# A change to a kernel

A Trainium2 kernel in raw Bass. Each change is traced through the code before it is run; then its result is given, and at the end why.

## The inputs

The reference program's inputs, by name, type and shape:

~~~text
x: float32 [4, 256, 256]
ctx_512: float32 [4, 256, 64]
g_xattn: float32 [1]
g_ffn: float32 [1]
L0_xattn_W0: float32 [8, 64, 32]
L0_xattn_a_self0: float32 [8, 32]
L0_xattn_a_neigh0: float32 [8, 32]
L0_xattn_b0: float32 [8, 32]
L0_xattn_W1: float32 [8, 256, 32]
L0_xattn_a_self1: float32 [8, 32]
L0_xattn_a_neigh1: float32 [8, 32]
L0_xattn_b1: float32 [8, 32]
L0_ffn_Wg1: float32 [8, 256]
L0_ffn_Wg2: float32 [8, 8]
L0_ffn_Wup: float32 [8, 128, 256]
L0_ffn_bup: float32 [8, 128]
L0_ffn_Wdown: float32 [8, 256, 128]
L0_ffn_bdown: float32 [8, 256]
~~~

## The kernel

This version passes the check below. Parts that the changes do not touch are left out, as marked.

~~~python
from contextlib import ExitStack
import numpy as np
import concourse.bass as bass
from concourse import mybir
ALU = mybir.AluOpType
ACT = mybir.ActivationFunctionType
AX = mybir.AxisListType
F32 = mybir.dt.float32
F32R = mybir.dt.float32r
BF16 = mybir.dt.bfloat16
I32 = mybir.dt.int32
U32 = mybir.dt.uint32
P = 128
B, N, D = 4, 256, 256
FIN = 64
H, FO = 8, 32
E, HE = 8, 128
T = B * N
NT = T // P
C = N // P
STEPS = B * E
PICK_LAG = 8
DOWN_LAG = PICK_LAG + 2
SILU_SLOTS = PICK_LAG + 1
HID_SLOTS = 3
WQ = 4
EQ = E // WQ
EPS = 1e-5
MASK = 1e10
LRELU = 0.2
PK_W0, PK_B0, PK_GATE, PK_BUP, PK_WG1, PK_WG2 = 0, 256, 258, 260, 268, 284
PK = PK_WG2 + E * E
def build(nc, x, ctx_in, ctx_t, small, w1, bias_2, b0_r, b1_r, wup, wdown, bdown_2, check_w, avec, out):
    with ExitStack() as stack:
        def sb(name, shape, dt=F32):
            return stack.enter_context(nc.sbuf_tensor(name, shape, dt))
        def sem(name):
            return stack.enter_context(nc.semaphore(name))
# ... lines 39 to 75 left out
        h1 = sb("h1", [P, B, C, N])
        h1_hi, h1_lo = sb("h1_hi", [P, B, C, N], F32R), sb("h1_lo", [P, B, C, N], F32R)
# ... lines 78 to 117 left out
        def slots(t):
            flat = t.rearrange("p b c n -> p (b c n)") if len(t.shape) == 4 else t.rearrange("p a b -> p (a b)")
            return [flat[:, k * C * N:(k + 1) * C * N].rearrange("p (c n) -> p c n", c=C) for k in range(4)]
        gz, gexp, pr, alpha_t = slots(elu_exp[:])
        sc, sc2, alpha, gh = slots(h1[:])
        feat, fprod, gh_t, spare_slot = slots(out_sb[:])
        mask, a01_bc, a23_bc, b_bc = slots(xn[:])
# ... lines 125 to 136 left out
        bank = stack.enter_context(nc.psum_tensor("bank", [P, 8, 512], F32))
        TURN, ONCE, TWICE, FEAT0, FEAT1 = (2, 0, 2, 0), 4, 5, (6, 7, 6, 7), (1, 3, 6, 7)
        XT, ROUTE, UP, PICK, DOWN = 0, 2, (4, 5), (1, 3), (6, 7)
        x_in = [sem(f"x_in{b}") for b in range(B)]
        ctx_ld, small_ld, w1_ld, bias_ld, wup_ld, wdown_ld, bdown_ld, check_ld = (
            sem(n) for n in ("ctx_ld", "small_ld", "w1_ld", "bias_ld", "wup_ld", "wdown_ld", "bdown_ld", "check_ld"))
        raw_zero, ident_bf_rdy, ident_rdy, pick_raw, pick_rdy, consts_rdy, ones_r_rdy, gates_rdy, bias_zero = (
            sem(n) for n in ("raw_zero", "ident_bf_rdy", "ident_rdy", "pick_raw", "pick_rdy", "consts_rdy", "ones_r_rdy",
                             "gates_rdy", "bias_zero"))
        ctx_hi_rdy, ctx_lo_rdy, w0_hi_rdy, w0_lo_rdy, w1_hi_rdy, w1_lo_rdy, wup_hi_rdy, wup_lo_rdy = (
            sem(n) for n in ("ctx_hi_rdy", "ctx_lo_rdy", "w0_hi_rdy", "w0_lo_rdy", "w1_hi_rdy", "w1_lo_rdy", "wup_hi_rdy",
                             "wup_lo_rdy"))
        wdown_hi_rdy, wdown_lo_rdy, bdown_hi_rdy, bdown_lo_rdy, wg1_hi_rdy, wg1_lo_rdy, bias_hi_rdy, bias_rdy = (
            sem(n) for n in ("wdown_hi_rdy", "wdown_lo_rdy", "bdown_hi_rdy", "bdown_lo_rdy", "wg1_hi_rdy", "wg1_lo_rdy",
                             "bias_hi_rdy", "bias_rdy"))
        top_rdy, onehot_rdy, turn_mm, onehot_t_rdy, once_mm, once_rdy, twice_mm, twice_rdy = (
            sem(n) for n in ("top_rdy", "onehot_rdy", "turn_mm", "onehot_t_rdy", "once_mm", "once_rdy", "twice_mm",
                             "twice_rdy"))
        feat0_mm, neg0_rdy, exp0_rdy, h1_rdy, h1_hi_rdy, h1_lo_rdy = (
            sem(n) for n in ("feat0_mm", "neg0_rdy", "exp0_rdy", "h1_rdy", "h1_hi_rdy", "h1_lo_rdy"))
        feat1_mm, neg1_rdy, exp1_rdy, elu1_rdy, xa_rdy = (
            sem(n) for n in ("feat1_mm", "neg1_rdy", "exp1_rdy", "elu1_rdy", "xa_rdy"))
        peaks_part, peaks_rdy, peaks_all_rdy, check_step, xsq_rdy, flag_step, good_rdy, flag_rdy = (
            sem(n) for n in ("peaks_part", "peaks_rdy", "peaks_all_rdy", "check_step", "xsq_rdy", "flag_step", "good_rdy",
                             "flag_rdy"))
        stat_rdy, mv_rdy, veps_rdy, rstd_rdy, xn_rdy, xt_mm, xt_hi_rdy, xt_lo_rdy = (
            sem(n) for n in ("stat_rdy", "mv_rdy", "veps_rdy", "rstd_rdy", "xn_rdy", "xt_mm", "xt_hi_rdy", "xt_lo_rdy"))
        gate_mm, gate_in_rdy, gate_h_rdy, logit_step, ldiff_rdy, lidx_rdy, lth_rdy, score_step, score_rdy, score_mm, score_t_rdy = (
            sem(n) for n in ("gate_mm", "gate_in_rdy", "gate_h_rdy", "logit_step", "ldiff_rdy", "lidx_rdy", "lth_rdy",
                             "score_step", "score_rdy", "score_mm", "score_t_rdy"))
        up_mm, pick_mm, silu_rdy, hid_rdy, hid_hi_rdy, hid_lo_rdy, down_mm, out_rdy, stored = (
            sem(n) for n in ("up_mm", "pick_mm", "silu_rdy", "hid_rdy", "hid_hi_rdy", "hid_lo_rdy", "down_mm", "out_rdy",
                             "stored"))
        g_bc_ld, g_graph_ld, g_stat, g_mv, g_vec, g_sqrt, g_feat_mm, g_feat, g_diag, g_row_mm, g_max, g_exp = (
            sem(n) for n in ("g_bc_ld", "g_graph_ld", "g_stat", "g_mv", "g_vec", "g_sqrt", "g_feat_mm", "g_feat", "g_diag",
                             "g_row_mm", "g_max", "g_exp"))
        g_alpha, g_alpha_mm, g_alpha_t, g_out_mm, g_z, g_neg, g_zexp, g_h, g_h_mm, g_h_t, g_xa = (
            sem(n) for n in ("g_alpha", "g_alpha_mm", "g_alpha_t", "g_out_mm", "g_z", "g_neg", "g_zexp", "g_h", "g_h_mm",
                             "g_h_t", "g_xa"))
        block = stack.enter_context(nc.Block())
        VEC_HEAD = 5
        VEC_LAYER = 4 + H * VEC_HEAD
        VEC_GRAPH = 6 + 2 * VEC_LAYER
        LOGIT_STEPS = 2 + C
        SCORE_STEPS = 9
        def pair(b):
            return slice(C * b, C * b + C)
        def turned_bank(b):
            return bank[:, TURN[b], 0:N].bitcast(BF16).rearrange("p (c n) -> p c n", c=C)
        def both(k):
            return bank[:, k, :].rearrange("p (c n) -> p c n", c=C)
        def quarter(q):
            return slice(q * EQ * HE, (q + 1) * EQ * HE), slice(q * EQ, (q + 1) * EQ)
        def on_general(eng, body):
            eng.wait_ge(flag_rdy, 1)
            v = eng.value_load(flag[0:1, 0:1])
            with eng.If(v != 0):
                body()
            with eng.Else():
                eng.wait_ge(flag_rdy, 1)
            eng.wait_ge(flag_rdy, 1)
        @block.sync
        def _(sp):
            def load_x(b):
                sp.dma_start(x_sb[:, pair(b), :], x[b].rearrange("(c p) d -> p c d", p=P)).then_inc(x_in[b], 16)
            load_x(0)
            load_x(1)
            sp.dma_start(small_sb[:], small).then_inc(small_ld, 16)
            sp.wait_ge(bias_zero, 1)
            sp.dma_start(bias_sb[0:33:32, :, :], bias_2).then_inc(bias_ld, 16)
            load_x(2)
            load_x(3)
            sp.dma_start(w1_sb[:], w1).then_inc(w1_ld, 16)
            sp.dma_start(wup_sb[:], wup).then_inc(wup_ld, 16)
            sp.dma_start(wdown_sb[:], wdown).then_inc(wdown_ld, 16)
            sp.dma_start(bdown_sb[:], bdown_2).then_inc(bdown_ld, 16)
            sp.dma_start(check_sb[:], check_w).then_inc(check_ld, 16)
            sp.dma_start(a_sb[:], avec.rearrange("k h o -> h k o")).then_inc(check_ld, 16)
            def store(run):
                for b in range(B):
                    sp.wait_ge(out_rdy, NT * run + C * (b + 1))
                    sp.dma_start(out[b].rearrange("(c p) d -> p c d", p=P), out_sb[:, pair(b), :]).then_inc(stored, 16)
                sp.wait_ge(stored, 16 * B * (run + 1))
            store(0)
            def general():
                sp.dma_start(b_bc[:, 0, :], b0_r.broadcast_to([P, H * FO])).then_inc(g_bc_ld, 16)
                sp.dma_start(b_bc[:, 1, :], b1_r.broadcast_to([P, H * FO])).then_inc(g_bc_ld, 16)
                for k in range(4):
                    sp.dma_start(a_bc[k][:, 0, :], avec[k].rearrange("h o -> (h o)").rearrange("(a n) -> a n", a=1)
                                 .broadcast_to([P, H * FO])).then_inc(g_bc_ld, 16)
                with sp.Fori(0, B) as b:
                    sp.wait_ge(g_xa, b + 1)
                    sp.dma_start(ctxt_b, ctx_t[:, bass.ds(b * N, N)]).then_inc(g_graph_ld, 16)
                store(1)
            on_general(sp, general)
        def row_power(pool, run, b):
            nb = run * B + b
            pool.wait_ge(mv_rdy, (nb + 1) * C)
            nc.gpsimd.tensor_scalar(veps[:, pair(b)], mv[:, pair(b), 1], EPS, None, ALU.add).then_inc(veps_rdy, 1)
            pool.wait_ge(veps_rdy, nb + 1)
            nc.gpsimd.tensor_tensor(rstd[:, pair(b)], veps[:, pair(b)], powers[:, 0:C], ALU.pow).then_inc(rstd_rdy, 1)
        def scores(pool, run, b):
            nb = run * B + b
            r = pair(b)
            done = [nb * SCORE_STEPS]
            def link(ins, chained=True):
                done[0] += 1
                ins.then_inc(score_step, 1)
                if chained:
                    pool.wait_ge(score_step, done[0])
            pool.wait_ge(lidx_rdy, C * (nb + 1))
            link(nc.gpsimd.tensor_copy(lidx_f[:, r, 0:2], lidx[:, r, 0:2]))
            pool.wait_ge(lth_rdy, nb + 1)
            link(nc.gpsimd.tensor_scalar(prob[:, 0, r], lth[:, r], 0.5, 0.5, ALU.mult, ALU.add), False)
            link(nc.gpsimd.tensor_scalar(prob[:, 1, r], lth[:, r], -0.5, 0.5, ALU.mult, ALU.add))
            for k in range(2):
                for t in range(C * b, C * b + C):
                    link(nc.gpsimd.tensor_scalar(hit[:, k, t, :], expert_no[:], lidx_f[:, t, k:k + 1], prob[:, k, t:t + 1],
                                                 ALU.is_equal, ALU.mult), k == 1 and t == C * b + C - 1)
            link(nc.gpsimd.tensor_tensor(score[:, r, :], hit[:, 0, r, :], hit[:, 1, r, :], ALU.add))
            link(nc.gpsimd.tensor_copy(score_hi[:, r, :], score[:, r, :]))
            if run >= 1:
                pool.wait_ge(score_mm, run * B)
            nc.gpsimd.tensor_copy(score_parts[:, r, 0:E], score_hi[:, r, :].bitcast(F32)).then_inc(score_rdy, 1)
            nc.gpsimd.tensor_tensor(score_parts[:, r, E:2 * E], score[:, r, :], score_hi[:, r, :].bitcast(F32),
                                    ALU.subtract).then_inc(score_rdy, 1)
            assert done[0] == (nb + 1) * SCORE_STEPS
        @block.gpsimd
        def _(pool):
            nc.gpsimd.memset(ident_bf[:], 0.0).then_inc(raw_zero, 1)
            nc.gpsimd.memset(pick_f, 0.0).then_inc(raw_zero, 1)
            nc.gpsimd.memset(ident[:], 0.0).then_inc(raw_zero, 1)
            pool.wait_ge(raw_zero, 1)
            nc.gpsimd.affine_select(out=ident_bf[:], in_=ident_bf[:], compare_op=ALU.not_equal, fill=1.0, base=0,
                                    pattern=[[-1, P]], channel_multiplier=1).then_inc(ident_bf_rdy, 1)
            pool.wait_ge(raw_zero, 3)
            nc.gpsimd.affine_select(out=ident[:], in_=ident[:], compare_op=ALU.not_equal, fill=1.0, base=0,
                                    pattern=[[-1, P]], channel_multiplier=1).then_inc(ident_rdy, 1)
            nc.gpsimd.affine_select(out=pick_f, in_=pick_f, compare_op=ALU.not_equal, fill=1.0, base=0,
                                    pattern=[[-1, E], [0, P]], channel_multiplier=1).then_inc(pick_raw, 1)
            pool.wait_ge(pick_raw, 1)
            nc.gpsimd.affine_select(out=pick_f, in_=pick_f, compare_op=ALU.not_equal, fill=1.0, base=-E,
                                    pattern=[[-1, E], [0, P]], channel_multiplier=1).then_inc(pick_raw, 1)
            nc.gpsimd.iota(expert_no[:], pattern=[[1, E]], base=0, channel_multiplier=0,
                           allow_small_or_imprecise_dtypes=True).then_inc(consts_rdy, 1)
            nc.gpsimd.memset(ones[:], 1.0).then_inc(consts_rdy, 1)
            nc.gpsimd.memset(powers[:, 0:NT], -0.5).then_inc(consts_rdy, 1)
            nc.gpsimd.memset(powers[:, NT:2 * NT], 0.5).then_inc(consts_rdy, 1)
            pool.wait_ge(consts_rdy, 4)
            for t in range(C * (B - 1), NT):
                pool.wait_ge(top_rdy, t + 1)
                nc.gpsimd.tensor_scalar(onehot[:, t, :], x_sb[:, t, :], top[:, t, 0:1], None, ALU.is_equal).then_inc(onehot_rdy, 1)
            pool.wait_ge(w1_hi_rdy, 1)
            nc.gpsimd.tensor_tensor(w1_lo[:], w1_sb[:], w1_hi[:].bitcast(F32), ALU.subtract).then_inc(w1_lo_rdy, 1)
            def wup_part(q):
                cols, _ = quarter(q)
                pool.wait_ge(wup_hi_rdy, q + 1)
                nc.gpsimd.tensor_tensor(wup_lo[:, :, cols], wup_sb[:, :, cols], wup_hi[:, :, cols].bitcast(F32),
                                        ALU.subtract).then_inc(wup_lo_rdy, 1)
            def wdown_part(q):
                _, es = quarter(q)
                pool.wait_ge(wdown_hi_rdy, q + 1)
                nc.gpsimd.tensor_tensor(wdown_lo[:, es, :], wdown_sb[:, es, :], wdown_hi[:, es, :].bitcast(F32),
                                        ALU.subtract).then_inc(wdown_lo_rdy, 1)
            wup_part(0)
            wup_part(1)
            row_power(pool, 0, 0)
            wup_part(2)
            wup_part(3)
            row_power(pool, 0, 1)
            wdown_part(0)
            scores(pool, 0, 0)
            wdown_part(1)
            row_power(pool, 0, 2)
            wdown_part(2)
            wdown_part(3)
            row_power(pool, 0, 3)
            scores(pool, 0, 1)
            done = [0]
            def link(ins):
                done[0] += 1
                ins.then_inc(check_step, 1)
                pool.wait_ge(check_step, done[0])
            def tt(o, a, b, op):
                link(nc.gpsimd.tensor_tensor(o, a, b, op))
            def ts(o, a, *rest):
                link(nc.gpsimd.tensor_scalar(o, a, *rest))
            def check_bound():
                pool.wait_ge(peaks_rdy, 1)
                nc.gpsimd.partition_all_reduce(peaks_all[:], peaks[:], P, bass.bass_isa.ReduceOp.max).then_inc(peaks_all_rdy, 1)
                pool.wait_ge(peaks_all_rdy, 1)
                cmax, c0, c1, as0, an0, as1, an1, b0max = (peaks_all[:, k:k + 1] for k in range(8))
# ... lines 329 to 339 left out
            def check_rows():
                pool.wait_ge(xsq_rdy, NT)
                ts(rms[:], xsq[:], 1.0 / D, EPS, ALU.mult, ALU.add)
                tt(rms[:], rms[:], powers[:, NT:2 * NT], ALU.pow)
                tt(lead[:], top[:, :, 0], top[:, :, 1], ALU.subtract)
                ts(size[:], top[:, :, 0], -1.0, 0.0, ALU.mult, ALU.max)
                ts(good[:], top[:, :, 0], 0.0, None, ALU.max)
# ... lines 347 to 350 left out
                tt(need[:], need[:], size[:], ALU.add)
                tt(lead[:], lead[:], need[:], ALU.subtract)
                ts(good[:], lead[:], 0.0, None, ALU.is_gt)
                nc.gpsimd.partition_all_reduce(good_all[:], good[:], P, bass.bass_isa.ReduceOp.add).then_inc(good_rdy, 1)
            check_bound()
            scores(pool, 0, 2)
            check_rows()
            scores(pool, 0, 3)
            def general():
                for b in range(B):
                    row_power(pool, 1, b)
                for b in range(B):
                    scores(pool, 1, b)
            on_general(pool, general)
        def act_xt(act, run, b):
            act.wait_ge(xt_mm, run * B + b + 1)
            nc.scalar.copy(xt_hi[:, b, :, :], both(XT)).then_inc(xt_hi_rdy, 1)
        def act_gate(act, run, b):
            act.wait_ge(gate_in_rdy, run * B + b + 1)
            nc.scalar.activation(gate_h[:, pair(b), :], gate_in[:, pair(b), :], ACT.Tanh).then_inc(gate_h_rdy, 1)
        def act_diff(act, run, b):
            act.wait_ge(ldiff_rdy, run * B + b + 1)
            nc.scalar.activation(lth[:, pair(b)], ldiff[:, pair(b)], ACT.Tanh, scale=0.5).then_inc(lth_rdy, 1)
        def act_silu(act, run, k):
            n = run * STEPS + k
            act.wait_ge(up_mm, n + 1)
            if n >= SILU_SLOTS:
                act.wait_ge(hid_rdy, n - SILU_SLOTS + 1)
            nc.scalar.activation(act_out[:, n % SILU_SLOTS, :], bank[:, UP[n % 2], 0:N], ACT.Silu,
                                 bias=bup_sb[:, k % E:k % E + 1]).then_inc(silu_rdy, 1)
        def act_hid(act, run, k):
            n = run * STEPS + k
            act.wait_ge(hid_rdy, n + 1)
            if n >= HID_SLOTS:
                act.wait_ge(down_mm, n - HID_SLOTS + 1)
            nc.scalar.copy(hid_hi[:, n % HID_SLOTS, :], hid[:, n % 2, :]).then_inc(hid_hi_rdy, 1)
        def act_experts(act, run):
            for i in range(STEPS + PICK_LAG):
                b, e = i // E, i % E
                if i < STEPS:
                    act_silu(act, run, i)
                    if b >= 1 and e == 1:
                        act_gate(act, run, b)
                    if b >= 1 and e == 2:
                        act_diff(act, run, b)
                if i >= PICK_LAG:
                    act_hid(act, run, i - PICK_LAG)
                if e == 4 and b + 1 < B:
                    act_xt(act, run, b + 1)
                if run == 0 and 12 <= i < 12 + NT:
                    t = i - 12
                    nc.scalar.activation(out_sq(t), x_sb[:, t, :], ACT.Square, accum_out=xsq[:, t:t + 1]).then_inc(xsq_rdy, 1)
        def out_sq(t):
            return h1[:, t // 2, t % 2, :]
        @block.scalar
        def _(act):
            act.dma_start(ctx_sb[:], ctx_in).then_inc(ctx_ld, 16)
            nc.scalar.preload_act_table(ACT.Exp)
            act.wait_ge(ctx_ld, 16)
            nc.scalar.copy(ctx_parts[:, :, 0:FIN], ctx_sb[:]).then_inc(ctx_hi_rdy, 1)
            def turned(b):
                act.wait_ge(turn_mm, b + 1)
                nc.scalar.copy(onehot_t[:, b, :, :], turned_bank(b)).then_inc(onehot_t_rdy, 1)
            def once_copy(b):
                act.wait_ge(once_mm, b + 1)
                nc.scalar.copy(once[:, b, :, :], bank[:, ONCE, 0:N].rearrange("p (c n) -> p c n", c=C)).then_inc(once_rdy, 1)
            def twice_copy(b):
                act.wait_ge(twice_mm, b + 1)
                nc.scalar.copy(twice[:, b, :], bank[:, TWICE, 0:N]).then_inc(twice_rdy, 1)
            def exp0(b):
                act.wait_ge(feat0_mm, b + 1)
                nc.scalar.activation(elu_exp[:, b, :, :], both(FEAT0[b]), ACT.Relu, scale=-1.0).then_inc(neg0_rdy, 1)
                act.wait_ge(neg0_rdy, b + 1)
                nc.scalar.activation(elu_exp[:, b, :, :], elu_exp[:, b, :, :], ACT.Exp, scale=-1.0).then_inc(exp0_rdy, 1)
            def h1_part(b):
                act.wait_ge(h1_rdy, b + 1)
                nc.scalar.copy(h1_hi[:, b, :, :], h1[:, b, :, :]).then_inc(h1_hi_rdy, 1)
            def exp1(b):
                act.wait_ge(feat1_mm, b + 1)
                nc.scalar.activation(elu_exp[:, b, :, :], both(FEAT1[b]), ACT.Relu, scale=-1.0).then_inc(neg1_rdy, 1)
                act.wait_ge(neg1_rdy, b + 1)
                nc.scalar.activation(elu_exp[:, b, :, :], elu_exp[:, b, :, :], ACT.Exp, scale=-1.0).then_inc(exp1_rdy, 1)
            def wup_part(q):
                cols, _ = quarter(q)
                act.wait_ge(wup_ld, 16)
                nc.scalar.copy(wup_hi[:, :, cols], wup_sb[:, :, cols]).then_inc(wup_hi_rdy, 1)
            def wdown_part(q):
                _, es = quarter(q)
                act.wait_ge(wdown_ld, 16)
                nc.scalar.copy(wdown_hi[:, es, :], wdown_sb[:, es, :]).then_inc(wdown_hi_rdy, 1)
# ... lines 441 to 445 left out
            nc.scalar.copy(bias_parts[:], bias_sb[:]).then_inc(bias_hi_rdy, 1)
            turned(1)
            twice_copy(0)
            nc.scalar.activation(gates[:], small_sb[:, PK_GATE:PK_BUP], ACT.Tanh).then_inc(gates_rdy, 1)
            turned(2)
            once_copy(1)
            act.wait_ge(w1_ld, 16)
            nc.scalar.copy(w1_hi[:], w1_sb[:]).then_inc(w1_hi_rdy, 1)
            exp0(0)
            twice_copy(1)
            once_copy(2)
            turned(3)
            wup_part(0)
            h1_part(0)
            exp0(1)
            twice_copy(2)
            once_copy(3)
            wup_part(1)
            h1_part(1)
            exp1(0)
            twice_copy(3)
            exp0(2)
            wup_part(2)
            exp1(1)
            h1_part(2)
            exp0(3)
            wup_part(3)
            wdown_part(0)
            h1_part(3)
            exp1(2)
            act_xt(act, 0, 0)
            wdown_part(1)
            exp1(3)
            act_gate(act, 0, 0)
            wdown_part(2)
            act_diff(act, 0, 0)
            wdown_part(3)
            act_experts(act, 0)
            def general():
                with act.Fori(0, B) as b:
                    act.wait_ge(g_vec, b * VEC_GRAPH + 1)
                    nc.scalar.activation(grstd[:], gve[:], ACT.Sqrt).then_inc(g_sqrt, 1)
                    for l in range(2):
                        act.wait_ge(g_feat_mm, b * 2 + (l + 1))
                        nc.scalar.copy(feat, bank[:, 0, :]).then_inc(g_feat, 1)
                        with act.Fori(0, H) as h:
                            turn = b * (2 * H) + h + (l * H + 1)
                            act.wait_ge(g_max, turn)
                            for c in range(C):
                                nc.scalar.activation(pr[:, c, :], sc2[:, c, :], ACT.Exp, bias=nmax[:, c:c + 1],
                                                     accum_out=psum_p[:, c:c + 1]).then_inc(g_exp, 1)
                            act.wait_ge(g_alpha_mm, turn)
                            nc.scalar.copy(alpha_t, bank[:, 2, :]).then_inc(g_alpha_t, 1)
                        act.wait_ge(g_z, b * 2 + (l + 1))
                        nc.scalar.activation(gneg, gz, ACT.Relu, scale=-1.0).then_inc(g_neg, 1)
                        act.wait_ge(g_neg, b * 2 + (l + 1))
                        nc.scalar.activation(gexp, gneg, ACT.Exp, scale=-1.0).then_inc(g_zexp, 1)
                        if l == 0:
                            act.wait_ge(g_h_mm, b + 1)
                            nc.scalar.copy(gh_t, bank[:, 4, :]).then_inc(g_h_t, 1)
                act_xt(act, 1, 0)
                act_gate(act, 1, 0)
                act_diff(act, 1, 0)
                act_experts(act, 1)
            on_general(act, general)
        def pe_xt(pe, run, b):
            nb = run * B + b
            if nb == 0:
                pe.wait_ge(ident_rdy, 1)
            else:
                pe.wait_ge(xt_lo_rdy, nb)
            pe.wait_ge(xn_rdy, C * (nb + 1))
            for c in range(C):
                for t in range(C):
                    mm = nc.tensor.transpose(both(XT)[:, c, t * P:(t + 1) * P], xn[:, C * b + t, c * P:(c + 1) * P], ident[:])
            mm.then_inc(xt_mm, 1)
        def pe_gate(pe, run, b):
            nb = run * B + b
            if nb == 0:
                pe.wait_ge(wg1_lo_rdy, 1)
            else:
                pe.wait_ge(score_t_rdy, nb)
            pe.wait_ge(xt_lo_rdy, nb + 1)
            for t in range(C):
                dst = bank[:, ROUTE, t * 2 * E:(t + 1) * 2 * E]
                for c in range(C):
                    nc.tensor.matmul(dst, xt_hi[:, b, c, t * P:(t + 1) * P], wg1_parts[:, c, :], start=(c == 0), stop=False)
                    mm = nc.tensor.matmul(dst, xt_lo[:, b, c, t * P:(t + 1) * P], wg1_parts[:, c, :],
                                          start=False, stop=(c == C - 1))
            mm.then_inc(gate_mm, 1)
        def pe_score(pe, run, b):
            pe.wait_ge(score_rdy, 2 * (run * B + b + 1))
            for t in range(C):
                mm = nc.tensor.transpose(bank[0:2 * E, ROUTE, t * P:(t + 1) * P], score_parts[:, C * b + t, :], ident[:])
            mm.then_inc(score_mm, 1)
        def pe_up(pe, run, k):
# ... lines 542 to 544 left out
            if n >= 2:
                pe.wait_ge(silu_rdy, n - 1)
            if n < E and n % EQ == 0:
                pe.wait_ge(wup_lo_rdy, n // EQ + 1)
            dst = bank[:, UP[n % 2], 0:N]
# ... lines 550 to 566 left out
        def pe_down(pe, run, k):
            n = run * STEPS + k
            b, e = k // E, k % E
            nb = run * B + b
            if n == 0:
                pe.wait_ge(bdown_lo_rdy, 1)
            if n < E and n % EQ == 0:
                pe.wait_ge(wdown_lo_rdy, n // EQ + 1)
            if e == 0 and nb < 2:
                pe.wait_ge(elu1_rdy, 3 + nb)
            if e == 0 and nb >= 2:
                pe.wait_ge(out_rdy, (nb - 1) * C)
            pe.wait_ge(hid_hi_rdy, n + 1)
            pe.wait_ge(hid_lo_rdy, n + 1)
            for t in range(C):
                dst = bank[:, DOWN[b % 2], t * D:(t + 1) * D]
                part = slice(t * P, (t + 1) * P)
                if e == 0:
                    nc.tensor.matmul(dst, score_t[:, b, part], bdown_hi[:], start=(t == 0), stop=False, skip_group_check=True)
                    nc.tensor.matmul(dst, score_t[:, b, part], bdown_lo[:], start=False, stop=False, skip_group_check=True)
                nc.tensor.matmul(dst, hid_hi[:, n % HID_SLOTS, part], wdown_hi[:, e, :], start=False, stop=False, skip_group_check=True)
                nc.tensor.matmul(dst, hid_hi[:, n % HID_SLOTS, part], wdown_lo[:, e, :], start=False, stop=False, skip_group_check=True)
                mm = nc.tensor.matmul(dst, hid_lo[:, n % HID_SLOTS, part], wdown_hi[:, e, :], start=False,
                                      stop=(e == E - 1), skip_group_check=True)
            mm.then_inc(down_mm, 1)
        def pe_experts(pe, run):
            for i in range(STEPS + DOWN_LAG):
                b, e = i // E, i % E
                if i < STEPS:
                    pe_up(pe, run, i)
                if PICK_LAG <= i < STEPS + PICK_LAG:
                    pe_pick(pe, run, i - PICK_LAG)
                if i >= DOWN_LAG:
                    pe_down(pe, run, i - DOWN_LAG)
                if e == 4 and b + 1 < B:
                    pe_xt(pe, run, b + 1)
                if e == 6 and b < B:
                    pe_score(pe, run, b)
                if e == 7 and b + 1 < B:
                    pe_gate(pe, run, b + 1)
        @block.tensor
        def _(pe):
            def turn(b):
                if b == 0:
                    pe.wait_ge(ident_bf_rdy, 1)
                if b >= 2:
                    pe.wait_ge(onehot_t_rdy, b - 1)
                pe.wait_ge(onehot_rdy, C * (b + 1))
                for i in range(C):
# ... lines 616 to 619 left out
            def once_part(b):
                if b == 0:
                    pe.wait_ge(ctx_lo_rdy, 1)
                else:
                    pe.wait_ge(once_rdy, b)
                pe.wait_ge(onehot_t_rdy, b + 1)
# ... lines 626 to 630 left out
            def twice_part(b):
                if b >= 1:
                    pe.wait_ge(twice_rdy, b)
                pe.wait_ge(once_rdy, b + 1)
                for j in range(C):
                    mm = nc.tensor.matmul(bank[:, TWICE, 0:N], once[:, b, j, :], onehot_t[:, b, j, :],
                                          start=(j == 0), stop=(j == C - 1))
                mm.then_inc(twice_mm, 1)
            def feat0(b):
# ... lines 640 to 643 left out
                if b >= 2:
                    pe.wait_ge(h1_rdy, b - 1)
                pe.wait_ge(twice_rdy, b + 1)
                for c in range(C):
                    dst = bank[:, FEAT0[b], c * N:(c + 1) * N]
                    nc.tensor.matmul(dst, bias_parts[:, 0, c * P:(c + 1) * P], ones_r[:], start=True, stop=False)
                    nc.tensor.matmul(dst, w0_hi[:, c * P:(c + 1) * P], twice[:, b, :], start=False, stop=False)
                    mm = nc.tensor.matmul(dst, w0_lo[:, c * P:(c + 1) * P], twice[:, b, :], start=False, stop=True)
                mm.then_inc(feat0_mm, 1)
            def feat1(b):
                if b == 0:
                    pe.wait_ge(w1_lo_rdy, 1)
                pe.wait_ge(h1_lo_rdy, b + 1)
                for t in range(C):
                    dst = bank[:, FEAT1[b], t * D:(t + 1) * D]
                    nc.tensor.matmul(dst, ones_r[:, 0:P], bias_parts[:, 1, :], start=True, stop=False)
                    for c in range(C):
                        rows = slice(t * P, (t + 1) * P)
                        nc.tensor.matmul(dst, h1_hi[:, b, c, rows], w1_hi[:, c, :], start=False, stop=False)
                        nc.tensor.matmul(dst, h1_hi[:, b, c, rows], w1_lo[:, c, :], start=False, stop=False)
                        mm = nc.tensor.matmul(dst, h1_lo[:, b, c, rows], w1_hi[:, c, :], start=False, stop=(c == C - 1))
                mm.then_inc(feat1_mm, 1)
            turn(0)
            once_part(0)
            turn(1)
# ... lines 669 to 688 left out
            def general():
                with pe.Fori(0, B) as b:
                    for l in range(2):
                        if l == 0:
                            pe.wait_ge(g_graph_ld, b * 16 + 16)
                        else:
                            pe.wait_ge(g_h_t, b + 1)
                        for j in range(C):
                            dst = bank[:, 0, j * D:(j + 1) * D]
                            if l == 0:
                                mm = nc.tensor.matmul(dst, ctxt_b[:, j * P:(j + 1) * P], w0_sb[0:FIN, :], start=True, stop=True)
                            else:
                                for c in range(C):
                                    mm = nc.tensor.matmul(dst, gh_t[:, c, j * P:(j + 1) * P], w1_sb[:, c, :],
                                                          start=(c == 0), stop=(c == C - 1))
                        mm.then_inc(g_feat_mm, 1)
                        with pe.Fori(0, H) as h:
                            turn = b * (2 * H) + h + (l * H + 1)
                            pe.wait_ge(g_diag, turn)
                            for j in range(C):
                                mm = nc.tensor.matmul(bank[:, 1, j * P:(j + 1) * P], ones[:], diag[:, j, :],
                                                      start=True, stop=True)
                            mm.then_inc(g_row_mm, 1)
                            pe.wait_ge(g_alpha, turn * 2)
                            for i in range(C):
                                for j in range(C):
                                    mm = nc.tensor.transpose(bank[:, 2, j * N + i * P:j * N + (i + 1) * P],
                                                             alpha[:, i, j * P:(j + 1) * P], ident[:])
                            mm.then_inc(g_alpha_mm, 1)
                            pe.wait_ge(g_alpha_t, turn)
                            for i in range(C):
                                for j in range(C):
                                    mm = nc.tensor.matmul(bank[:, 3, bass.ds(h * FO + i * D, FO)],
                                                          alpha_t[:, j, i * P:(i + 1) * P],
                                                          feat[:, j, bass.ds(h * FO, FO)],
                                                          start=(j == 0), stop=(j == C - 1))
                            mm.then_inc(g_out_mm, 1)
                        if l == 0:
                            pe.wait_ge(g_h, b * 2 + 1)
                            for i in range(C):
                                for c in range(C):
                                    mm = nc.tensor.transpose(bank[:, 4, c * N + i * P:c * N + (i + 1) * P],
                                                             gh[:, i, c * P:(c + 1) * P], ident[:])
                            mm.then_inc(g_h_mm, 1)
                pe_xt(pe, 1, 0)
                pe_gate(pe, 1, 0)
                pe_experts(pe, 1)
            on_general(pe, general)
        def dve_stats(dve, run, b):
            for t in range(C * b, C * b + C):
                nc.vector.bn_stats(stat[:, t, :], xa[:, t, :]).then_inc(stat_rdy, 1)
            for t in range(C * b, C * b + C):
                dve.wait_ge(stat_rdy, NT * run + t + 1)
                nc.vector.bn_aggr(mv[:, t, :], stat[:, t, :]).then_inc(mv_rdy, 1)
        def dve_norm(dve, run, b):
            dve.wait_ge(rstd_rdy, run * B + b + 1)
            for t in range(C * b, C * b + C):
                nc.vector.tensor_scalar(xn[:, t, :], xa[:, t, :], mv[:, t, 0:1], rstd[:, t:t + 1],
                                        ALU.subtract, ALU.mult).then_inc(xn_rdy, 1)
        def dve_xt(dve, run, b):
            dve.wait_ge(xt_hi_rdy, run * B + b + 1)
            nc.vector.tensor_tensor(xt_lo[:, b, :, :], both(XT), xt_hi[:, b, :, :].bitcast(F32), ALU.subtract).then_inc(xt_lo_rdy, 1)
        def dve_gate_sum(dve, run, b):
            dve.wait_ge(gate_mm, run * B + b + 1)
            nc.vector.tensor_reduce(gate_in[:, pair(b), :],
                                    bank[:, ROUTE, 0:C * 2 * E].rearrange("p (t k e) -> p t e k", t=C, k=2),
                                    AX.X, ALU.add).then_inc(gate_in_rdy, 1)
        def dve_logits(dve, run, b):
            nb = run * B + b
            r = pair(b)
            done = [nb * LOGIT_STEPS]
            def link(ins, chained=True):
                done[0] += 1
                ins.then_inc(logit_step, 1)
                if chained:
                    dve.wait_ge(logit_step, done[0])
            dve.wait_ge(gate_h_rdy, nb + 1)
            link(nc.vector.tensor_tensor(gate_prod[:],
                                         gate_h[:, r, :].rearrange("p t (a k) -> p t a k", a=1).broadcast_to([P, C, E, E]),
                                         wg2_sb.rearrange("p (a e) k -> p a e k", a=1).broadcast_to([P, C, E, E]), ALU.mult))
            link(nc.vector.tensor_reduce(logits[:, r, :], gate_prod[:], AX.X, ALU.add))
            for t in range(C * b, C * b + C):
                link(nc.vector.max(ltop[:, t, :], logits[:, t, :]), t == C * b + C - 1)
            nc.vector.tensor_tensor(ldiff[:, r], ltop[:, r, 0], ltop[:, r, 1], ALU.subtract).then_inc(ldiff_rdy, 1)
            for t in range(C * b, C * b + C):
                nc.vector.max_index(lidx[:, t, :], ltop[:, t, :], logits[:, t, :]).then_inc(lidx_rdy, 1)
            assert done[0] == (nb + 1) * LOGIT_STEPS
        def dve_scores(dve, run, b):
            dve.wait_ge(score_mm, run * B + b + 1)
            nc.vector.tensor_copy(score_t[:, b, :], bank[0:2 * E, ROUTE, 0:N]).then_inc(score_t_rdy, 1)
# ... lines 779 to 787 left out
        def dve_weigh_lo(dve, run, k):
            n = run * STEPS + k
            dve.wait_ge(hid_hi_rdy, n + 1)
            if n >= HID_SLOTS:
                dve.wait_ge(down_mm, n - HID_SLOTS + 1)
            nc.vector.tensor_tensor(hid_lo[:, n % HID_SLOTS, :], hid[:, n % 2, :], hid_hi[:, n % HID_SLOTS, :].bitcast(F32),
                                    ALU.subtract).then_inc(hid_lo_rdy, 1)
        def dve_finish(dve, run, b):
            dve.wait_ge(down_mm, (run * B + b + 1) * E)
            if run == 1 and b == 0:
                dve.wait_ge(stored, 16 * B)
            for t in range(C):
                nc.vector.scalar_tensor_tensor(out=out_sb[:, C * b + t, :], in0=bank[:, DOWN[b % 2], t * D:(t + 1) * D],
                                               scalar=gates[:, 1:2], in1=xa[:, C * b + t, :],
                                               op0=ALU.mult, op1=ALU.add).then_inc(out_rdy, 1)
        def dve_experts(dve, run, extra):
            for i in range(STEPS + PICK_LAG + 1):
                b, e = i // E, i % E
                if e == 0 and 1 <= b < B:
                    dve_gate_sum(dve, run, b)
                if PICK_LAG <= i < STEPS + PICK_LAG:
                    dve_weigh(dve, run, i - PICK_LAG)
                if i > PICK_LAG:
                    dve_weigh_lo(dve, run, i - PICK_LAG - 1)
                if e == 1 and 1 <= b < B:
                    dve_logits(dve, run, b)
                for step in extra.get(i, ()):
                    step()
                if e == 3 and b >= 2:
                    dve_finish(dve, run, b - 2)
                if e == 5 and b + 1 < B:
                    dve_xt(dve, run, b + 1)
                if e == 6 and b + 2 < B:
                    dve_norm(dve, run, b + 2)
                if e == 7 and b < B:
                    dve_scores(dve, run, b)
            dve_finish(dve, run, B - 1)
        @block.vector
        def _(dve):
            nc.vector.memset(bias_sb[:], 0.0).then_inc(bias_zero, 1)
            nc.vector.memset(ones_r[:].bitcast(F32), 1.0).then_inc(ones_r_rdy, 1)
            nc.vector.memset(peaks[:], 0.0).then_inc(peaks_part, 1)
            def rows_top(b):
                dve.wait_ge(x_in[b], 16)
                for t in range(C * b, C * b + C):
                    nc.vector.max(top[:, t, :], x_sb[:, t, :]).then_inc(top_rdy, 1)
                for t in range(C * b, C * b + C if b < B - 1 else C * b):
                    dve.wait_ge(top_rdy, t + 1)
                    nc.vector.tensor_scalar(onehot[:, t, :], x_sb[:, t, :], top[:, t, 0:1], None,
                                            ALU.is_equal).then_inc(onehot_rdy, 1)
            def elu0(b):
                dve.wait_ge(exp0_rdy, b + 1)
                nc.vector.scalar_tensor_tensor(out=h1[:, b, :, :], in0=elu_exp[:, b, :, :], scalar=-1.0,
                                               in1=both(FEAT0[b]), op0=ALU.add, op1=ALU.max).then_inc(h1_rdy, 1)
            def elu0_lo(b):
                dve.wait_ge(h1_hi_rdy, b + 1)
                nc.vector.tensor_tensor(h1_lo[:, b, :, :], h1[:, b, :, :], h1_hi[:, b, :, :].bitcast(F32),
                                        ALU.subtract).then_inc(h1_lo_rdy, 1)
            def elu1(b):
                dve.wait_ge(exp1_rdy, b + 1)
                nc.vector.scalar_tensor_tensor(out=elu_exp[:, b, :, :], in0=elu_exp[:, b, :, :], scalar=-1.0,
                                               in1=both(FEAT1[b]), op0=ALU.add, op1=ALU.max).then_inc(elu1_rdy, 1)
            def gated(b):
                dve.wait_ge(elu1_rdy, b + 1)
                if b == 0:
                    dve.wait_ge(gates_rdy, 1)
                nc.vector.scalar_tensor_tensor(out=xa[:, pair(b), :], in0=elu_exp[:, b, :, :], scalar=gates[:, 0:1],
                                               in1=x_sb[:, pair(b), :], op0=ALU.mult, op1=ALU.add).then_inc(xa_rdy, 1)
            def stats(b):
                dve.wait_ge(xa_rdy, b + 1)
                dve_stats(dve, 0, b)
            rows_top(0)
            dve.wait_ge(ctx_hi_rdy, 1)
            nc.vector.tensor_tensor(ctx_parts[:, :, FIN:2 * FIN], ctx_sb[:], ctx_parts[:, :, 0:FIN].bitcast(F32),
                                    ALU.subtract).then_inc(ctx_lo_rdy, 1)
            rows_top(1)
            dve.wait_ge(small_ld, 16)
            dve.wait_ge(w0_hi_rdy, 1)
            nc.vector.tensor_tensor(w0_lo[:], w0_sb, w0_hi[:].bitcast(F32), ALU.subtract).then_inc(w0_lo_rdy, 1)
            dve.wait_ge(bias_hi_rdy, 1)
            nc.vector.tensor_tensor(bias_parts[32:33, :, :], bias_sb[32:33, :, :], bias_parts[32:33, :, :].bitcast(F32),
                                    ALU.subtract).then_inc(bias_rdy, 1)
            rows_top(2)
            rows_top(3)
            nc.vector.tensor_copy(wg1_parts[:, :, 0:E], wg1_sb).then_inc(wg1_hi_rdy, 1)
            dve.wait_ge(wg1_hi_rdy, 1)
            nc.vector.tensor_tensor(wg1_parts[:, :, E:2 * E], wg1_sb, wg1_parts[:, :, 0:E].bitcast(F32),
                                    ALU.subtract).then_inc(wg1_lo_rdy, 1)
            dve.wait_ge(pick_raw, 2)
            nc.vector.tensor_copy(pick[:], pick_f).then_inc(pick_rdy, 1)
            elu0(0)
            elu0_lo(0)
            elu0(1)
            dve.wait_ge(bdown_ld, 16)
            nc.vector.tensor_copy(bdown_hi[:], bdown_sb[:]).then_inc(bdown_hi_rdy, 1)
            elu0_lo(1)
            dve.wait_ge(bdown_hi_rdy, 1)
            nc.vector.tensor_tensor(bdown_lo[:], bdown_sb[:], bdown_hi[:].bitcast(F32), ALU.subtract).then_inc(bdown_lo_rdy, 1)
            elu1(0)
            gated(0)
            elu0(2)
            stats(0)
            elu1(1)
            elu0_lo(2)
            dve_norm(dve, 0, 0)
            elu0(3)
            gated(1)
            elu0_lo(3)
            stats(1)
            elu1(2)
            dve_xt(dve, 0, 0)
            gated(2)
            dve_norm(dve, 0, 1)
            dve_gate_sum(dve, 0, 0)
            elu1(3)
            dve_logits(dve, 0, 0)
            def check_peaks():
                w0t = check_sb[:, 0:C * FIN].rearrange("p (c k) -> p c k", c=C)
                w1t = check_sb[:, C * FIN:].rearrange("p (c k) -> p c k", c=C)
                dve.wait_ge(check_ld, 32)
                dve.wait_ge(peaks_part, 1)
                nc.vector.tensor_reduce(peaks[:, 0:1], ctx_sb[:], AX.XY, ALU.max, apply_absolute_value=True).then_inc(peaks_part, 1)
                nc.vector.tensor_reduce(colsum[:, 0:2], w0t, AX.X, ALU.add, apply_absolute_value=True).then_inc(peaks_part, 1)
                nc.vector.tensor_reduce(colsum[:, 2:4], w1t, AX.X, ALU.add, apply_absolute_value=True).then_inc(peaks_part, 1)
                nc.vector.tensor_reduce(peaks[0:H, 3:7], a_sb[:], AX.X, ALU.add, apply_absolute_value=True).then_inc(peaks_part, 1)
                nc.vector.tensor_reduce(peaks[:, 7:8], b0_sb, AX.X, ALU.max, apply_absolute_value=True).then_inc(peaks_part, 1)
                dve.wait_ge(peaks_part, 6)
                nc.vector.tensor_reduce(peaks[:, 1:3], colsum[:].rearrange("p (k c) -> p k c", c=2), AX.X, ALU.max
                                        ).then_inc(peaks_rdy, 1)
            def check_flag():
                dve.wait_ge(good_rdy, 1)
                nc.vector.tensor_reduce(flag_f[:], good_all[:], AX.X, ALU.min).then_inc(flag_step, 1)
                dve.wait_ge(flag_step, 1)
                nc.vector.tensor_scalar(flag_f[:], flag_f[:], float(P), None, ALU.is_lt).then_inc(flag_step, 1)
                dve.wait_ge(flag_step, 2)
                nc.vector.tensor_copy(flag[:], flag_f[:]).then_inc(flag_rdy, 1)
            dve_experts(dve, 0, {0: [lambda: stats(2)], 1: [lambda: gated(3)], 2: [lambda: stats(3)], 20: [check_peaks],
                                 STEPS: [check_flag]})
            def general():
                nc.vector.memset(nmax[:], 0.0).then_inc(g_xa, 1)
                for t in range(NT):
                    nc.vector.bn_stats(xstat[:, t, :], x_sb[:, t, :]).then_inc(g_stat, 1)
                for t in range(NT):
                    dve.wait_ge(g_stat, t + 1)
                    nc.vector.bn_aggr(xmv[:, t, :], xstat[:, t, :]).then_inc(g_mv, 1)
                dve.wait_ge(g_mv, NT)
                with dve.Fori(0, B) as b:
                    def link(ins, base):
                        ins.then_inc(g_vec, 1)
                        dve.wait_ge(g_vec, base)
# ... lines 938 to 941 left out
                    for c in range(C):
                        rows = x_sb[:, bass.ds(b * C + c, 1), :].rearrange("p a n -> p (a n)")
                        link(nc.vector.tensor_scalar(mask[:, c, :], rows, xmv[:, bass.ds(b * C + c, 1), 0],
                                                     grstd[:, c:c + 1], ALU.subtract, ALU.mult), g0 + (3 + c))
                    link(nc.vector.tensor_scalar(mask, mask, -1.0, 1.0, ALU.mult, ALU.add), g0 + 5)
                    link(nc.vector.tensor_scalar(mask, mask, -MASK, None, ALU.mult), g0 + 6)
# ... lines 948 to 998 left out
_OUT = ("out", (B, N, D))
def kernel(x, ctx_512, g_xattn, g_ffn, L0_xattn_W0, L0_xattn_a_self0, L0_xattn_a_neigh0, L0_xattn_b0, L0_xattn_W1,
# ... lines 1001 to 1004 left out
    def a(v):
        return np.asarray(v)
    def by_partition(v):
        return v.reshape(-1, P, v.shape[-1]).transpose(1, 0, 2).reshape(P, -1)
# ... lines 1009 to 1038 left out
    for name, v in arrays.items():
        feed[f"in_{name}"] = np.ascontiguousarray(v)
        args.append(nc.dram_tensor(f"in_{name}", v.shape, mybir.dt.from_np(v.dtype), kind="ExternalInput").ap())
    args.append(nc.dram_tensor(_OUT[0], _OUT[1], F32, kind="ExternalOutput").ap())
# ... lines 1043 to 1050 left out
~~~

## The check

Each version is built for the chip and then run in the instruction-level simulator with its race detector on. The run must end, and the outputs must be finite and agree with the reference within bounds. A version can fail by a data race, a semaphore race, a deadlock, NaN or inf, wrong values, a read of memory that it has not written, or a refusal by the build. The simulator fills memory that was never written with NaN and refuses most reads of bytes that still belong to an earlier tile. The race detector takes semaphore waits and drains, with what follows from them, as order. Queue order serves between TensorE's matmuls and transposes, except in the row-tile case below; on another engine it does not order a compute instruction's write after an earlier compute instruction's read, whatever the distance. It also counts as data races, when nothing orders them, two engines on one PSUM bank and 32-partition quadrant, reads included; two matmuls from different row tiles of one tiling mode into one bank and quadrant; and two Pool instructions in which different Q7 cores both read or both write the same 16 partitions, the cores being counted from each operand's start partition. A wait on an engine's compute instruction covers its earlier compute instructions. Most reads of SBUF or PSUM bytes last written under another tensor's name are refused, padding included.

## Change 1, to the kernel above

~~~diff
--- before.py
+++ after.py
@@ -301,16 +301,19 @@
             wup_part(0)
             wup_part(1)
             row_power(pool, 0, 0)
+            pool.wait_ge(h1_hi_rdy, 3)
+            nc.gpsimd.tensor_tensor(h1_lo[:, 2, :, :], h1[:, 2, :, :], h1_hi[:, 2, :, :].bitcast(F32),
+                                    ALU.subtract).then_inc(h1_lo_rdy, 1)
             wup_part(2)
+            row_power(pool, 0, 1)
             wup_part(3)
-            row_power(pool, 0, 1)
+            scores(pool, 0, 0)
+            row_power(pool, 0, 2)
             wdown_part(0)
-            scores(pool, 0, 0)
             wdown_part(1)
-            row_power(pool, 0, 2)
+            row_power(pool, 0, 3)
             wdown_part(2)
             wdown_part(3)
-            row_power(pool, 0, 3)
             scores(pool, 0, 1)
             done = [0]
             def link(ins):
@@ -384,15 +387,17 @@
             if n >= HID_SLOTS:
                 act.wait_ge(down_mm, n - HID_SLOTS + 1)
             nc.scalar.copy(hid_hi[:, n % HID_SLOTS, :], hid[:, n % 2, :]).then_inc(hid_hi_rdy, 1)
-        def act_experts(act, run):
+        def act_experts(act, run, extra):
             for i in range(STEPS + PICK_LAG):
                 b, e = i // E, i % E
                 if i < STEPS:
                     act_silu(act, run, i)
                     if b >= 1 and e == 1:
                         act_gate(act, run, b)
-                    if b >= 1 and e == 2:
+                    if e == 1 + min(b, 1):
                         act_diff(act, run, b)
+                for step in extra.get(i, ()):
+                    step()
                 if i >= PICK_LAG:
                     act_hid(act, run, i - PICK_LAG)
                 if e == 4 and b + 1 < B:
@@ -455,32 +460,28 @@
             twice_copy(1)
             once_copy(2)
             turned(3)
-            wup_part(0)
             h1_part(0)
             exp0(1)
             twice_copy(2)
             once_copy(3)
+            wup_part(0)
+            h1_part(1)
             wup_part(1)
-            h1_part(1)
             exp1(0)
             twice_copy(3)
             exp0(2)
-            wup_part(2)
             exp1(1)
             h1_part(2)
             exp0(3)
-            wup_part(3)
-            wdown_part(0)
+            wup_part(2)
             h1_part(3)
             exp1(2)
             act_xt(act, 0, 0)
-            wdown_part(1)
+            wup_part(3)
+            wdown_part(0)
             exp1(3)
             act_gate(act, 0, 0)
-            wdown_part(2)
-            act_diff(act, 0, 0)
-            wdown_part(3)
-            act_experts(act, 0)
+            act_experts(act, 0, {2: [lambda: wdown_part(1)], 4: [lambda: wdown_part(2)], 6: [lambda: wdown_part(3)]})
             def general():
                 with act.Fori(0, B) as b:
                     act.wait_ge(g_vec, b * VEC_GRAPH + 1)
@@ -505,8 +506,7 @@
                             nc.scalar.copy(gh_t, bank[:, 4, :]).then_inc(g_h_t, 1)
                 act_xt(act, 1, 0)
                 act_gate(act, 1, 0)
-                act_diff(act, 1, 0)
-                act_experts(act, 1)
+                act_experts(act, 1, {})
             on_general(act, general)
         def pe_xt(pe, run, b):
             nb = run * B + b
@@ -600,7 +600,7 @@
                     pe_down(pe, run, i - DOWN_LAG)
                 if e == 4 and b + 1 < B:
                     pe_xt(pe, run, b + 1)
-                if e == 6 and b < B:
+                if e == 5 and b < B:
                     pe_score(pe, run, b)
                 if e == 7 and b + 1 < B:
                     pe_gate(pe, run, b + 1)
@@ -817,10 +817,10 @@
                     dve_finish(dve, run, b - 2)
                 if e == 5 and b + 1 < B:
                     dve_xt(dve, run, b + 1)
-                if e == 6 and b + 2 < B:
+                if e == 6 and b < B:
+                    dve_scores(dve, run, b)
+                if e == 7 and b + 2 < B:
                     dve_norm(dve, run, b + 2)
-                if e == 7 and b < B:
-                    dve_scores(dve, run, b)
             dve_finish(dve, run, B - 1)
         @block.vector
         def _(dve):
@@ -864,10 +864,10 @@
             dve.wait_ge(small_ld, 16)
             dve.wait_ge(w0_hi_rdy, 1)
             nc.vector.tensor_tensor(w0_lo[:], w0_sb, w0_hi[:].bitcast(F32), ALU.subtract).then_inc(w0_lo_rdy, 1)
+            rows_top(2)
             dve.wait_ge(bias_hi_rdy, 1)
             nc.vector.tensor_tensor(bias_parts[32:33, :, :], bias_sb[32:33, :, :], bias_parts[32:33, :, :].bitcast(F32),
                                     ALU.subtract).then_inc(bias_rdy, 1)
-            rows_top(2)
             rows_top(3)
             nc.vector.tensor_copy(wg1_parts[:, :, 0:E], wg1_sb).then_inc(wg1_hi_rdy, 1)
             dve.wait_ge(wg1_hi_rdy, 1)
@@ -888,19 +888,18 @@
             elu0(2)
             stats(0)
             elu1(1)
-            elu0_lo(2)
             dve_norm(dve, 0, 0)
             elu0(3)
             gated(1)
             elu0_lo(3)
+            dve_xt(dve, 0, 0)
+            elu1(2)
             stats(1)
-            elu1(2)
-            dve_xt(dve, 0, 0)
+            dve_gate_sum(dve, 0, 0)
             gated(2)
-            dve_norm(dve, 0, 1)
-            dve_gate_sum(dve, 0, 0)
             elu1(3)
             dve_logits(dve, 0, 0)
+            dve_norm(dve, 0, 1)
             def check_peaks():
                 w0t = check_sb[:, 0:C * FIN].rearrange("p (c k) -> p c k", c=C)
                 w1t = check_sb[:, C * FIN:].rearrange("p (c k) -> p c k", c=C)
@@ -921,7 +920,7 @@
                 nc.vector.tensor_scalar(flag_f[:], flag_f[:], float(P), None, ALU.is_lt).then_inc(flag_step, 1)
                 dve.wait_ge(flag_step, 2)
                 nc.vector.tensor_copy(flag[:], flag_f[:]).then_inc(flag_rdy, 1)
-            dve_experts(dve, 0, {0: [lambda: stats(2)], 1: [lambda: gated(3)], 2: [lambda: stats(3)], 20: [check_peaks],
+            dve_experts(dve, 0, {0: [lambda: stats(2)], 1: [lambda: gated(3)], 2: [lambda: stats(3)], 11: [check_peaks],
                                  STEPS: [check_flag]})
             def general():
                 nc.vector.memset(nmax[:], 0.0).then_inc(g_xa, 1)
~~~

### Trace

1. The diff, hunk by hunk.
 - Pool prologue: adds `pool.wait_ge(h1_hi_rdy, 3)` and a subtraction writing `h1_lo[:, 2]`, incrementing `h1_lo_rdy`. It also reorders the wup/wdown parts, `row_power` 1 to 3 and `scores(0)`.
 - `act_experts`: gains `extra`; `act_diff` for b = 0 moves to i = 1.
 - ACT prologue: wup/wdown copies move; wdown parts 1, 2, 3 go to i = 2, 4, 6.
 - ACT general: `act_diff(1,0)` goes inside the experts.
 - PE: `pe_score` at e = 5 (bank 2).
 - DVE experts: `dve_scores` at e = 6, `dve_norm` at e = 7.
 - DVE prologue: `rows_top(2)` before `bias_rdy`.
 - DVE prologue: `elu0_lo(2)` removed; `dve_xt(0)`, `elu1(2)`, `stats(1)`, `dve_gate_sum(0)` and `dve_norm(1)` reordered.
 - `check_peaks` moves from 20 to 11.

2. Legality of the Pool instruction. Its operands `h1`, `h1_hi` and `h1_lo` are SBUF tensors of [P, 2, 256]. The Trainium skill's GPSIMD reference bars Pool from PSUM, and none is used here. `h1[:, 2]` is written by `elu0(2)` and `h1_hi[:, 2]` by ACT's `h1_part(2)`, the third `h1_hi_rdy` increment. ACT's `h1_part(2)` itself waited for `h1_rdy` 3, so both inputs exist when the wait passes. The operands are sound.

3. Who now increments `h1_lo_rdy`? DVE issues `elu0_lo(0)`, `elu0_lo(1)`, `elu0_lo(3)`, each `.then_inc(h1_lo_rdy, 1)`. Pool issues one for b = 2. The total is still 4, from two engines. The reader is `feat1(b)`: `pe.wait_ge(h1_lo_rdy, b + 1)`. For b = 0 the value is 1 and for b = 1 it is 2. Whether Pool's increment could come before DVE's second has to be tested, as does whether DVE's third could come before Pool's.

4. First direction, Pool before DVE's `elu0_lo(1)`. Pool waits for `h1_hi_rdy` 3, and earlier runs `row_power(0, 0)`, which waits for `mv_rdy` 2. That comes from DVE's `stats(0)`, issued after `elu0_lo(1)`. `stats(0)` waits for `xa_rdy` from `gated(0)`, after `elu1(0)`. By the check, a wait on a DVE instruction covers its earlier ones, so increments 1 and 2 are both DVE's. `feat1(0)` and `feat1(1)` are sound.

5. Second direction, DVE's `elu0_lo(3)` against Pool's b = 2. Before `elu0_lo(3)`, DVE passes these waits:
 - `elu1(1)`: `exp1_rdy` 2, from ACT after `feat1(1)`, which needs only value 2.
 - `dve_norm(0, 0)`: `rstd_rdy` 1, from the Pool instruction immediately before the new wait, hence not the subtraction.
 - `elu0(3)`: `exp0_rdy` 4. ACT reaches `exp0(3)` after `h1_part(2)`, with `feat0_mm` 4 from PE.
 - `gated(1)`: `elu1_rdy` 2.
 - `elu0_lo(3)`: `h1_hi_rdy` 4. ACT's `h1_part(3)` follows `wup_part(2)`, whose only wait is `wup_ld`, and needs `h1_rdy` 4.
 None of these waits on `h1_lo_rdy` 3 or on a later Pool product such as `wup_lo_rdy` 3. ACT's `exp1(2)`, the first consumer of `feat1(2)`, comes after `h1_part(3)`. So Pool's subtraction and DVE's `elu0_lo(3)` are unordered.

6. Consequence for `feat1(2)`: its `pe.wait_ge(h1_lo_rdy, 3)` can be met by DVE 0, 1, 3 or by DVE 0, 1 and Pool 2. In the first case PE reads `h1_lo[:, 2]` through `nc.tensor.matmul(dst, h1_lo[:, b, c, rows], ...)` before Pool has written it. Lines 669 to 688, with PE's call order, are left out. For b = 2, `feat1` itself prints only this wait. An earlier PE wait there covering Pool's subtraction would have to be on a later Pool product, or on another engine's increment that follows from one. The Pool instruction is slower per two-input element than DVE by the GPSIMD reference, so the bad order is not remote, though Pool has a head start.

7. `feat1(3)` waits for 4, the total, so both writers are covered.

8. Deadlock in the new orders? DVE `dve_xt(0, 0)` before `elu1(2)`: it waits for ACT's `act_xt`, which follows `exp1(2)`. That needs `feat1(2)`, whose inputs are already issued before `dve_xt`. `pe_xt` needs `xn_rdy` 2, from `dve_norm(0, 0)`, issued earlier. `row_power(0, 1)` on Pool needs `mv_rdy` 4 from `stats(1)`, after `elu1(2)`; the chain needs Pool only up to the subtraction. `scores(0)` needs `lth_rdy` 1 from ACT i = 1, behind `act_silu(1)`, which needs `up_mm` 2 and `wup_lo_rdy` 1. That closes without a cycle.

9. Expert loop. PE i = 2 needs `wup_lo_rdy` 2 and i = 6 needs 4; Pool gives part 3 before `scores(0)`. `pe_xt(1)` at i = 4 needs `xn_rdy` 4, from `dve_norm(0, 1)`, issued before the DVE loop. `pe_score(0)` at i = 5 needs `score_rdy` 2, reached without any later PE work. `dve_norm(2)` at i = 7 serves `pe_xt(2)` at i = 12. Pool's wdown parts 1 to 3 wait for ACT i = 2, 4, 6, ahead of `pe_down(6)` at i = 16.

10. Other reuse. ACT's `out_sq` writes `h1[:, 2]` from i = 16. Pool's read precedes its `wup_lo` part 2, which PE waits for before n = 4, which ACT awaits through `up_mm`. This is ordered. `pe_score` rewrites bank 2 only after `score_rdy`, downstream of `dve_gate_sum`. `check_peaks` at 11 has its own waits `check_ld` 32 and `peaks_part`. `rows_top(2)` ahead of the bias step waits only for `x_in[2]`.

11. Weighing. The one fault found is `h1_lo_rdy`, counted by two unordered engines, with the wait for 3 satisfiable by either. The same gap leaves a possible data race on `h1_lo[:, 2]`, but that depends on the wait being met by the wrong increment. The ambiguous wait exists on every schedule, so a semaphore race is the forecast.

Verdict before the run: it fails with a semaphore race (chance of passing: 4 in 100).

### Result

The version failed with a semaphore race.

~~~text
SemaphoreRace: DVE (I-2670) increments semaphore 150:h1_lo_rdy from 3 to 4 and is not ordered after PE (I-1130)'s wait for it >= 3, which can be met by Pool (I-153) (incremented it to 3) and also by this update: on hardware the wait may pass after either.
~~~

## Trying a fix

Steps 5 and 6 found this: PE (I-1130) is `feat1(2)` waiting for 3, Pool (I-153) the subtraction for b = 2, and DVE (I-2670) `elu0_lo(3)`. On `h1_lo_rdy`, DVE's last increment must be ordered after Pool's, which a wait for 3 supplies.

~~~diff
--- before.py
+++ after.py
@@ -892,4 +892,5 @@
             elu0(3)
             gated(1)
+            dve.wait_ge(h1_lo_rdy, 3)
             elu0_lo(3)
             dve_xt(dve, 0, 0)
~~~

Before `elu0_lo(3)`, count 3 can come only from DVE 0, DVE 1 and Pool 2, so the fourth increment follows all that `feat1(2)` counts. The new wait closes no cycle: Pool needs `stats(0)`, issued earlier, and ACT's `h1_part(2)`, which needs only `feat1(1)` and `elu0(2)`. The total stays 4. The remaining risk is a second fault in the reordered stages, some resting on left-out lines. Chance of passing: 90 in 100.

The patched version passed the check.

The pass confirms that the patched order is free of the reported race and of deadlock; it was not run on a chip. The patch cures the fault and gives up DVE's overlap with Pool's subtraction at `elu0_lo(3)`. The cause's "must be ordered after Pool's" is too narrow: after PE's wait would also do.

## Why change 1 failed

A later increment is safe when it is ordered after the wait, or after the increments that the wait counted; that is the settled rule for such waits. Before the change one engine made all four in program order. After it, DVE's increment for b = 3 was ordered neither after PE's wait for 3 nor after Pool's increment. A chip could be harmed (not run). The Trainium skill's architecture overview says engines run in parallel, synchronized only by semaphores. PE could read `h1_lo[:, 2]` before Pool wrote it.

The trace in hindsight. Steps 3 to 6 decided it, with step 4 closing the early direction through `mv_rdy` 2. Step 5's reach through `feat0_mm` 4 and step 6's remark about earlier PE waits rested on PE's call order, which is left out; the message settles that DVE's last increment was not ordered after the wait, and that the wait can be met by Pool's increment and also by DVE's. The printed code answers step 6's remark: past the subtraction, the first Pool product that PE waits for is `wup_lo_rdy` 3, in `pe_up` at n = 4, after `silu_rdy` 3, which ACT gives only after `exp1(3)` and so after `feat1(3)`. Step 10's "waits only for `x_in[2]`" is false: `rows_top(2)` also waits for `top_rdy` 5 and 6, which DVE's own earlier instructions give, so no deadlock follows. Step 6's remark on Pool being slower is a guess about timing; in the reported run Pool's increment came before DVE's last. The possible data race on `h1_lo[:, 2]` that step 11 names is closed in the patched version, since the third increment is now Pool's. The findings of steps 8 and 9 that nothing deadlocks are supported by its pass, as it keeps those orders and adds one wait.

To carry over. When one iteration of a counted series moves to another engine, check whether its increment still shares the counter: if another engine's later increment can also reach the value that the consumer waits for, the count no longer names the iteration.
